# Transformer layer with rotary grouped-query attention and top-two mixture of experts

A Trainium2 kernel in raw Bass, and a series of changes to it. Each change is traced through the code, then its result is given.

The kernel normalizes the input, projects and rotates queries and keys, runs the routed expert products in slots of 128 rows, and then runs attention per group and projects the result back. At the test's shapes `NP` is 12, `SLOTS` is 39 (with `E` = 8), `STEPS` and `KT` are 8, and `G` is 8. The last `SHARED` slots also carry 32 score items, which find the row maxima of the first two half-groups: `pe` scores them into the three `mx_ps` areas, `act` takes a gain and `dve` takes the maxima. Each engine follows its own instruction stream, and counting semaphores order them: `gu_ready`, `silu_ready`, `act_ready`, `y_ready` and `y_copied` through a slot, `mx_scored`, `gain_ready` and `mx_taken` through the items. `sp` stores expert outputs with `store_y`, loads the query, key and maximum stacks, and later refills them in `period` as attention frees them.

## The inputs

The reference program's inputs, by name, type and shape:

~~~text
L0_attn_x: float32 [2, 1024, 256]
L0_attn_W_q: float32 [256, 256]
L0_attn_W_k: float32 [256, 64]
L0_attn_W_v: float32 [256, 64]
L0_attn_W_o: float32 [256, 256]
L0_ffn_Wr: float32 [256, 8]
L0_ffn_Wg: float32 [8, 256, 256]
L0_ffn_Wu: float32 [8, 256, 256]
L0_ffn_Wd: float32 [8, 256, 256]
~~~

## The kernel

This version passes the check below. Parts that the changes do not touch are left out, as marked.

~~~python
import math
from contextlib import ExitStack
import numpy as np
import concourse.bass as bass
from concourse import mybir
F32 = mybir.dt.float32
F32R = mybir.dt.float32r
BF16 = mybir.dt.bfloat16
I32 = mybir.dt.int32
U32 = mybir.dt.uint32
ALU = mybir.AluOpType
ACT = mybir.ActivationFunctionType
X_AXIS = mybir.AxisListType.X
P = 128
HD = 16
LN_EPS = 1e-5
CLAMP = 7.0
FAR = 3.0e38
def build(nc, x, w_q, w_k, w_v, w_o, w_r, w_g, w_u, w_d, cos_t, sin_t, out):
    B, S, D = x.shape
    C = D // P
    NH = w_q.shape[1] // HD
    KV = w_k.shape[1] // HD
    R = NH // KV
    E, _, F = w_g.shape
    NT = B * S // P
    ST_T = S // P
    G = B * KV
    HALF = S // 2
    KT = S // P
    QT = HALF // P
    TB = 4
    STACK = 4 * HD
    QUART = HALF // 2
    KCOLS = HALF + QUART
    SLOTS = 2 * NT + E - 1
    STEPS = R // 2 * QT
    TURN = 4
    NI = 4 * STEPS + 1
    NTAKEN = 3 * STEPS + 1
    NV = KV * HD + E
# ... lines 42 to 45 left out
    q_hl = nc.dram_tensor("q_hl", [B, NH, 2 * HD, S], F32, kind="Internal").ap()
    k_st = nc.dram_tensor("k_st", [B, KV, STACK, 2, KCOLS], F32, kind="Internal").ap()
    xn_d = nc.dram_tensor("xn_d", [NT * P, D], F32, kind="Internal").ap()
    rows_out = nc.dram_tensor("rows_out", [SLOTS * P, D], F32, kind="Internal").ap()
    with ExitStack() as ctx:
        def sb(name, shape, dt=F32):
            return ctx.enter_context(nc.sbuf_tensor(name, shape, dt))
        def sem(name):
            return ctx.enter_context(nc.semaphore(name))
# ... lines 55 to 57 left out
        KC = KV // 2
# ... lines 59 to 114 left out
        def in_spare(n, width):
            return spare[:, n * width:(n + 1) * width]
# ... lines 117 to 144 left out
        bank = [ctx.enter_context(nc.psum_tensor(f"bank{i}", [P, 1024], F32)) for i in range(4)]
        def half_bank(i):
            return bank[i // 2][:, 512 * (i % 2):512 * (i % 2) + 512]
# ... lines 148 to 162 left out
        def side(o, s):
            return o.rearrange("p (n d) -> p n d", d=32)[:, :, HD * s:HD * (s + 1)]
        x_loaded = [sem(f"x_loaded{k}") for k in range(4)]
        small_loaded = sem("small_loaded")
# ... lines 167 to 215 left out
        k_summed = sem("k_summed")
        ka_loaded = [sem(f"ka_loaded{p}") for p in range(2)]
        kb_loaded = [sem(f"kb_loaded{p}") for p in range(2)]
        v_staged = sem("v_staged")
        mx_scored = sem("mx_scored")
        mx_taken = sem("mx_taken")
        gain_ready = sem("gain_ready")
        neg_mx_ready = sem("neg_mx_ready")
# ... lines 224 to 237 left out
        BLOCKS = 2 * B
        PARTS = [(k, 2) for k in range(BLOCKS - 1)] + [(k, m) for k in range(BLOCKS) for m in range(2)] + [(BLOCKS - 1, 2)]
        NP = len(PARTS)
        VECTOR_COS = (3, 5, 7)
        AHEAD = 2
        def part_rows(q):
            return P if PARTS[q][1] < 2 else KV * HD
        def part_cols(q):
            return HALF if PARTS[q][1] < 2 else KCOLS
        def vector_cos(q):
            return PARTS[q][0] == BLOCKS - 1 or q in VECTOR_COS
        def projected(k, m):
            if k == BLOCKS - 1:
                return pj_ps[k][m]
            return xn_t[k][:, m, :] if m < 2 else rope_hi[k][:, 0:HALF].bitcast(F32)
        def stored_before(q):
            return sum(32 if PARTS[o][1] < 2 else 64 for o in range(q % 3, q, 3))
        SHARED = 21
        def shared_with(t):
            n = t - (SLOTS - SHARED)
            if n < 0:
                return []
            return list(range(4 * STEPS * n // SHARED, 4 * STEPS * (n + 1) // SHARED))
        def out_tiles(n):
            return (range(0, KT), range(KT, KT + QT), range(KT + QT, NT))[n]
        def first_use(k):
            return 4 * k + (k > 0)
        def scored(v, i):
            return NI * v + i + (1 if isinstance(v, int) and v == 0 and i < TURN else 0)
        def taken(v, n):
            return NTAKEN * v + n - 1 + (1 if isinstance(v, int) and v == 0 and n < TURN else 0)
        def took_a(k):
            return 3 * k + (2 if k else 1)
        def took_b1(k):
            return took_a(k) + 1
        def took_b0(k):
            return took_a(k) + 2
        block = ctx.enter_context(nc.Block())
        @block.sync
        def _(sp):
            for k in range(2 * B):
                sp.dma_start(xs[:, k * TB:(k + 1) * TB, :], xt[:, k * TB:(k + 1) * TB, :]).then_inc(x_loaded[k], 16)
            wo_rows = w_o.rearrange("(r c s d) n -> r s d c n", r=R, s=2, d=HD)
            with sp.Fori(0, E) as e:
                for c in range(C):
                    sp.dma_start(wgu[:, e, c, 0:F], w_g[e, c * P:(c + 1) * P, :]).then_inc(experts_loaded, 16)
                    sp.dma_start(wgu[:, e, c, F:2 * F], w_u[e, c * P:(c + 1) * P, :]).then_inc(experts_loaded, 16)
                    sp.dma_start(wdn[:, e, c, :], w_d[e, c * P:(c + 1) * P, :]).then_inc(experts_loaded, 16)
            for r in range(R):
                for s in range(2):
                    sp.dma_start(wo_s[32 * r + HD * s:32 * r + HD * (s + 1), :, :], wo_rows[r, s]).then_inc(wo_loaded, 16)
            def store_part(q):
                k, m = PARTS[q]
                n, done = q % 3, qk_stored[q % 3]
                b, cols = k // 2, slice(k % 2 * HALF, (k % 2 + 1) * HALF)
                sp.wait_ge(lo_ready, q + 1)
                if m < 2:
                    q_rows = q_hl[b, 8 * m:8 * m + 8, :, cols].rearrange("n (s d) q -> s n d q", s=2)
                    sp.dma_start(q_rows[0], rope_hi[n][:, 0:HALF].bitcast(F32)).then_inc(done, 16)
                    sp.dma_start(q_rows[1], rope_lo[n][:, 0:HALF].bitcast(F32)).then_inc(done, 16)
                else:
                    for j, half in enumerate((rope_hi, rope_hi, rope_lo, rope_lo)):
                        sp.dma_start(k_st[b, :, HD * j:HD * (j + 1), k % 2, :],
                                     half[n][0:KV * HD, :].bitcast(F32)).then_inc(done, 16)
            def store_y(t, i):
                sp.wait_ge(y_copied, t + 1)
                sp.dma_start(rows_out[bass.ts(t, P), :], y_s[i]).then_inc(y_stored[i], 16)
            for q in range(NP):
                store_part(q)
                if q >= 2:
                    store_y(q - 2, (q - 2) % 4)
            for t in range(NP - 2, NP):
                store_y(t, t % 4)
            def load_q(g, h, i, heads=(0, 1)):
                b, kv = g // KV, g % KV
                src = q_hl[b].rearrange("(r k) d q -> k d r q", k=KV)[kv][:, :, h * HALF:(h + 1) * HALF]
                for s in heads:
                    for j in range(2):
                        rows_from = STACK * s + 2 * HD * j
                        sp.dma_start(qs[i][rows_from:rows_from + 2 * HD, :, :].bitcast(F32),
                                     src[:, s::2, :]).then_inc(q_loaded[i], 16)
            def load_ka(g, p):
                src = k_st[g // KV, g % KV]
                sp.dma_start(ka[p][0:STACK, :, :].bitcast(F32), src[:, :, QUART:KCOLS]).then_inc(ka_loaded[p], 16)
                sp.dma_start(ka[p][STACK:P, :, :].bitcast(F32), src[:, :, 0:HALF]).then_inc(ka_loaded[p], 16)
            def load_kb(g, p):
                src = k_st[g // KV, g % KV]
                for s in range(2):
                    sp.dma_start(kb[p][STACK * s:STACK * (s + 1), :, :].bitcast(F32),
                                 src[:, :, 0:HALF]).then_inc(kb_loaded[p], 16)
            def load_m(i):
                for s in range(2):
                    for row, part in ((STACK * s, m_hi), (STACK * s + 1, m_lo)):
                        sp.dma_start(ms[i][row:row + 1, :, :].rearrange("o j (t c) -> o (j t) c", c=P).bitcast(F32),
                                     part[i][STEPS * s:STEPS * (s + 1), :].bitcast(F32)).then_inc(m_loaded[i], 16)
            for m in range(3):
                sp.wait_ge(qk_stored[m], stored_before(NP + m))
            for t in range(NP, SLOTS):
                if t == SLOTS - 7:
                    sp.wait_ge(mx_taken, taken(1, TURN))
                    load_m(0)
                n = t - NP
                if n == 0:
                    load_ka(0, 0)
                elif n in (1, 2, 3, 4):
                    load_q(0, (n - 1) // 2, (n - 1) // 2, [(n - 1) % 2])
                elif n == 5:
                    load_ka(1, 1)
                elif n == 6:
                    load_kb(0, 0)
                elif n in (7, 8, 9, 10):
                    load_q(1, (n - 7) // 2, 2 + (n - 7) // 2, [(n - 7) % 2])
                store_y(t, t % 4)
            def period(g, p, last):
                sp.wait_ge(st_ready, 2 * KT * 2 * g + 1)
                load_kb(g + 1, 1 - p)
                if not last:
                    sp.wait_ge(mx_scored, NI * (2 * g + 2) - 1)
                    load_ka(g + 2, p)
                for h in range(2):
                    u = 2 * g + h
                    sp.wait_ge(mx_taken, taken(u + 2, TURN))
                    load_m(1 - h)
                    if not last:
                        sp.wait_ge(st_ready, 2 * KT * (u + 1))
                        load_q(g + 2, h, 2 * p + h)
            with sp.Fori(0, G // 2 - 1) as j:
                for p in range(2):
                    period(2 * j + p, p, False)
            period(G - 2, 0, True)
            sp.wait_ge(mx_taken, taken(2 * G, 1))
            load_m(1)
            for t in range(NT):
                sp.wait_ge(fin_ready, t + 1)
                sp.dma_start(out_t[:, t, :], fin[t % 4]).then_inc(stored[t % 4], 16)
            for i in range(4):
                sp.wait_ge(stored[i], 16 * NT // 4)
        @block.gpsimd
        def _(pool):
# ... lines 377 to 407 left out
            def gather_rows(t):
                pool.indirect_dma_start(
                    out=rows[t % 4], out_offset=None, in_=xn_d[:, :],
                    in_offset=bass.IndirectOffsetOnAxis(ap=token_of[:, t:t + 1], axis=0)).then_inc(rows_loaded[t % 4], 16)
            def times_cos(q):
                (k, m), n, rows_q = PARTS[q], q % 3, part_rows(q)
                if not vector_cos(q):
                    pool.wait_ge(pj_copied, 3 * k + m + 1)
                    if q >= 3:
                        pool.wait_ge(hi_ready, q - 2)
                        pool.wait_ge(lo_ready, q - 2)
                    pool.tensor_tensor(rope_a[n][0:rows_q, 0:HALF], projected(k, m)[0:rows_q, :],
                                       cos_s[0:rows_q, k % 2 * HALF:(k % 2 + 1) * HALF], ALU.mult).then_inc(cos_done, 1)
            def times_sin(q):
                (k, m), n, rows_q = PARTS[q], q % 3, part_rows(q)
                pool.wait_ge(swapped, q + 1)
                pool.tensor_tensor(rope_b[n][0:rows_q, :], rope_b[n][0:rows_q, :],
                                   sin_s[0:rows_q, k % 2 * HALF:(k % 2 + 1) * HALF], ALU.mult).then_inc(sin_done, 1)
# ... lines 426 to 438 left out
            for t in range(4, SLOTS):
                pool.wait_ge(xt_ready, t - 3)
                gather_rows(t)
                q = t - 4 + AHEAD
                if q < NP:
                    if q >= 3:
                        times_cos(q)
                    times_sin(q)
            def stage_v(g, p):
                pool.tensor_copy(v_st[p][:, :, 0:HD],
                                 v_all[:, (g // KV) * ST_T:(g // KV + 1) * ST_T, (g % KV) * HD:(g % KV + 1) * HD]).then_inc(v_staged, 1)
# ... lines 450 to 470 left out
            MIX_UNITS = 12
# ... lines 472 to 489 left out
        def _(act):
            def by_chunk(w):
                return w.rearrange("(c p) n -> p c n", p=P)
            act.dma_start(wvr[:, :, 0:KV * HD], by_chunk(w_v)).then_inc(small_loaded, 16)
            act.dma_start(wvr[:, :, KV * HD:], by_chunk(w_r)).then_inc(small_loaded, 16)
# ... lines 495 to 498 left out
            def copy_columns(k):
                for c in range(C):
                    act.wait_ge(tr_ready, C * k + c + 1)
                    act.activation(xn_t[k][:, c, :], tr_ps[c], ACT.Copy).then_inc(xn_t_ready, 1)
                act.wait_ge(xn_ready, 2 * (k + 1))
                act.dma_start(xn_d[k * TB * P:(k + 1) * TB * P, :].rearrange("(t p) d -> p t d", p=P),
                              xn[:, k * TB:(k + 1) * TB, :]).then_inc(xn_stored, 16)
# ... lines 506 to 526 left out
            def high_part(q):
                n, rows_q = q % 3, part_rows(q)
                act.wait_ge(rope_done, q + 1)
                if q >= 3:
                    act.wait_ge(qk_stored[n], stored_before(q))
                act.activation(rope_hi[n][0:rows_q, 0:part_cols(q)], rope_a[n][0:rows_q, 0:part_cols(q)],
                               ACT.Copy).then_inc(hi_ready, 1)
            def take_gain(v, k):
                i = first_use(k)
                act.wait_ge(mx_scored, scored(v, i))
                act.activation(gain[k % 2], mx_ps[i % 3], ACT.Relu).then_inc(gain_ready, 1)
            def first_gains(items):
                for n in items:
                    if n % 2 == 0:
                        take_gain(n // (2 * STEPS), n // 2 % STEPS)
            def expert(t, i, first=False, last=False, beside=()):
                first_gains(beside[0:1])
                act.wait_ge(gu_ready, t + 1)
                act.activation(act_g[i], gu_ps[i][:, 0:F], ACT.Silu).then_inc(silu_ready, 1)
                if not last:
                    act.wait_ge(xt_ready, t + 2)
                    act.activation(rows_t[1 - i].rearrange("p c n -> p (c n)"), xt_ps[1 - i],
                                   ACT.Copy).then_inc(rows_t_ready, 1)
                if not first:
                    act.wait_ge(ht_ready, t)
                    act.activation(act_t[1 - i].rearrange("p c n -> p (c n)"), ht_ps[1 - i],
                                   ACT.Copy).then_inc(act_t_ready, 1)
                first_gains(beside[1:])
            act.wait_ge(xt_ready, 1)
            act.activation(rows_t[0].rearrange("p c n -> p (c n)"), xt_ps[0],
                           ACT.Copy).then_inc(rows_t_ready, 1)
            for q in range(AHEAD - 1):
                high_part(q)
            for t in range(NP):
                expert(t, t % 2, first=t == 0)
                if t + AHEAD - 1 < NP:
                    high_part(t + AHEAD - 1)
            for t in range(NP, SLOTS):
                expert(t, t % 2, last=t == SLOTS - 1, beside=shared_with(t))
            act.wait_ge(ht_ready, SLOTS)
            act.activation(act_t[(SLOTS - 1) % 2].rearrange("p c n -> p (c n)"), ht_ps[(SLOTS - 1) % 2],
                           ACT.Copy).then_inc(act_t_ready, 1)
            def exps(u, first=False, ahead=True):
                for kt in range(KT):
                    s = KT * u + kt
                    if not first or kt >= 2:
                        act.wait_ge(products_done, s - 1)
                    for j in range(2):
                        act.wait_ge(st_ready, 2 * s + j + 1)
                        act.activation(probs[kt % 2][:, 2 * j:2 * j + 2, :].rearrange("p r q -> p (r q)"),
                                       st_ps[j][:, :], ACT.Exp, scale=1.0 / math.sqrt(HD)).then_inc(exp_done, 1)
                    if ahead:
                        take_gain(u + 2, kt)
            exps(0, True)
            with act.Fori(1, 2 * G - 2) as u:
                exps(u)
            for u in range(2 * G - 2, 2 * G):
                exps(u, ahead=False)
        @block.vector
        def _(dve):
            dve.sem_inc(o_free, 1)
            for b in range(B):
                for h in range(2):
                    k = 2 * b + h
                    t0 = b * ST_T + h * TB
                    N_LN = 2
# ... lines 593 to 621 left out
            def link(ins):
                ins.then_inc(route, 1)
                n_route[0] += 1
                dve.wait_ge(route, n_route[0])
# ... lines 626 to 628 left out
            def pick(lg, k):
                link(nc.vector.tensor_reduce(top[:, k, :], lg[:, :, :], X_AXIS, ALU.max))
                link(nc.vector.tensor_tensor(cand[:, :, :], lg[:, :, :],
                                             top[:, k, :].unsqueeze(2).to_broadcast([P, NT, E]), ALU.is_ge))
                link(nc.vector.scalar_tensor_tensor(cand[:, :, :], cand[:, :, :], -float(E), numbers,
                                                    ALU.mult, ALU.add))
                link(nc.vector.tensor_reduce(choice[:, k, :], cand[:, :, :], X_AXIS, ALU.min))
                link(nc.vector.tensor_tensor(onehot[:, k, :, :], cand[:, :, :],
                                             choice[:, k, :].unsqueeze(2).to_broadcast([P, NT, E]), ALU.is_equal))
# ... lines 638 to 657 left out
            while step < E:
                a, z = cum[csrc] if step > 1 else n_tiles, cum[1 - csrc]
                nc.vector.tensor_copy(z[:, 0:step], a[:, 0:step])
                link(nc.vector.tensor_tensor(z[:, step:], a[:, step:], a[:, 0:E - step], ALU.add))
# ... lines 662 to 688 left out
            def rope_sum(q):
                if 1 <= q <= NP:
                    n, rows_q = (q - 1) % 3, part_rows(q - 1)
                    dve.wait_ge(cos_done, q)
                    dve.wait_ge(sin_done, q)
                    added = nc.vector.tensor_tensor(rope_a[n][0:rows_q, 0:HALF], rope_a[n][0:rows_q, 0:HALF],
                                                    rope_b[n][0:rows_q, :], ALU.add)
                    if PARTS[q - 1][1] < 2:
                        added.then_inc(rope_done, 1)
                    else:
                        added.then_inc(k_summed, 1)
                        dve.wait_ge(k_summed, sum(PARTS[o][1] == 2 for o in range(q)))
                        nc.vector.tensor_tensor(rope_a[n][0:rows_q, HALF:KCOLS], rope_a[n][0:rows_q, 0:QUART],
                                                rope_a[n][0:rows_q, QUART:HALF], ALU.subtract).then_inc(rope_done, 1)
            def rope_step(q):
                if 2 <= q <= NP + 1:
                    n, rows_q = (q - 2) % 3, part_rows(q - 2)
                    dve.wait_ge(hi_ready, q - 1)
                    dve.wait_ge(rope_done, q - 1)
                    if q >= 5:
                        dve.wait_ge(qk_stored[n], stored_before(q - 2))
                    cols_q = part_cols(q - 2)
                    nc.vector.tensor_tensor(rope_lo[n][0:rows_q, 0:cols_q], rope_a[n][0:rows_q, 0:cols_q],
                                            rope_hi[n][0:rows_q, 0:cols_q].bitcast(F32), ALU.subtract).then_inc(lo_ready, 1)
                if q < NP:
                    (k, m), n, rows_q = PARTS[q], q % 3, part_rows(q)
                    if k < BLOCKS - 1:
                        dve.wait_ge(pj_copied, 3 * k + m + 1)
                    else:
                        dve.wait_ge(pj_ready, 3 * k + m + 1)
                    if q >= 3:
                        dve.wait_ge(rope_done, q - 2)
                    nc.vector.stream_shuffle(rope_b[n][0:rows_q, :], projected(k, m)[0:rows_q, :],
                                             [d ^ 1 for d in range(32)]).then_inc(swapped, 1)
                    if vector_cos(q):
                        dve.wait_ge(hi_ready, q - 2)
                        dve.wait_ge(lo_ready, q - 2)
                        nc.vector.tensor_tensor(rope_a[n][0:rows_q, 0:HALF], projected(k, m)[0:rows_q, :],
                                                cos_s[0:rows_q, k % 2 * HALF:(k % 2 + 1) * HALF], ALU.mult).then_inc(cos_done, 1)
# ... lines 728 to 742 left out
            def take_a(v, h, k):
                i = first_use(k) + 1
                dve.wait_ge(mx_scored, scored(v, i))
                nc.vector.reduce_max(mx[h][:, STEPS + k, 0:1], mx_ps[i % 3], axis=X_AXIS).then_inc(mx_taken, 1)
            def take_b(v, h, k):
                i = first_use(k) + 2
                dve.wait_ge(mx_scored, scored(v, i))
                nc.vector.reduce_max(mx[h][:, STEPS + k, 1:2], mx_ps[i % 3], axis=X_AXIS).then_inc(mx_taken, 1)
                dve.wait_ge(mx_scored, scored(v, i + 1))
                dve.wait_ge(gain_ready, STEPS * v + k + 1)
                nc.vector.tensor_tensor_reduce(larger, mx_ps[(i + 1) % 3], gain[k % 2], scale=1.0, scalar=-FAR,
                                               op0=ALU.add, op1=ALU.max,
                                               accum_out=mx[h][:, k, 0:1]).then_inc(mx_taken, 1)
            def join_maxima(v, h):
                dve.wait_ge(mx_taken, taken(v, NTAKEN))
                nc.vector.tensor_reduce(neg_mx[:, :], mx[h][:, :, :], X_AXIS, ALU.max, negate=True).then_inc(neg_mx_ready, 1)
            def split_maxima(v, h, i, sent):
                dve.wait_ge(mx_scored, i)
                if sent is not None:
                    dve.wait_ge(m_loaded[h], sent)
                turned = mx_ps[TURN % 3][0:R * QT, 0:P]
                nc.vector.tensor_copy(m_hi[h][:, :], turned).then_inc(m_hi_ready, 1)
                dve.wait_ge(m_hi_ready, v + 1)
                nc.vector.tensor_tensor(m_lo[h][:, :], turned, m_hi[h][:, :].bitcast(F32), ALU.subtract).then_inc(mx_taken, 1)
            def first_max(n):
                v, k = n // (2 * STEPS), n // 2 % STEPS
                if n % 2 == 0:
                    take_a(v, v, k)
                else:
                    take_b(v, v, k)
                    if v and k == 0:
                        split_maxima(0, 0, scored(1, TURN), None)
                    if k == STEPS - 1:
                        join_maxima(v, v)
            def expert(t, i):
                dve.wait_ge(silu_ready, t + 1)
                nc.vector.tensor_scalar(act_g[i], act_g[i], CLAMP, -CLAMP, ALU.min, ALU.max).then_inc(clip_done, 1)
                dve.wait_ge(clip_done, t + 1)
                nc.vector.tensor_tensor(act_h[i], gu_ps[i][:, F:2 * F], act_g[i], ALU.mult).then_inc(act_ready, 1)
            def take_y(t, q, i, stores, y=None):
                dve.wait_ge(y_ready, t + 1)
                if stores is not None:
                    dve.wait_ge(y_stored[q], stores)
                nc.vector.tensor_copy(y_s[q], y_ps[i] if y is None else y).then_inc(y_copied, 1)
            for t in range(NP):
                expert(t, t % 2)
                if t >= 2:
                    take_y(t - 2, (t - 2) % 4, t % 2, 16 * ((t - 2) // 4) if t >= 6 else None)
                rope_sum(t + AHEAD)
                rope_step(t + AHEAD)
            for t in range(NP, SLOTS):
                todo = shared_with(t)
                for n in todo[0:1]:
                    first_max(n)
                expert(t, t % 2)
                for n in todo[1:]:
                    first_max(n)
                take_y(t - 2, (t - 2) % 4, t % 2, 16 * ((t - 2) // 4))
            for t in range(SLOTS - 2, SLOTS):
                take_y(t, t % 4, t % 2, 16 * (t // 4), last_y_ps if t == SLOTS - 1 else None)
            def turn_output(u, first=False):
                dve.wait_ge(products_done, KT * (u + 1))
                if not first:
                    dve.wait_ge(divided, u)
                nc.vector.transpose(o_q, o_ps).then_inc(o_free, 1)
            def invert_sums(u):
                dve.wait_ge(o_free, u + 2)
                nc.vector.reciprocal(rden[:, :], o_q.rearrange("p (n d) -> p n d", d=32)[:, :, HD]).then_inc(rden_ready, 1)
            def turn_back(g, h):
                dve.wait_ge(divided, 2 * g + h + 1)
                dve.wait_ge(o_t_free, g + h)
                nc.vector.transpose(o_t[h], o_n[h]).then_inc(attn_ready, 1)
            def group(g, p, first=False):
                for h in range(2):
                    u = 2 * g + h
                    begun = first and h == 0
                    for k in range(STEPS):
# ... lines 820 to 827 left out
                        if k == 0:
                            split_maxima(u + 1, 1 - h, scored(u + 2, TURN), None if begun else 64 * (g + h))
                    turn_output(u, first and h == 0)
            for g in range(G - 1):
# ... lines 832 to 836 left out
            def finish(n):
                for t in out_tiles(n):
                    dve.wait_ge(wo_ready, t + 1)
                    if t >= 4:
                        dve.wait_ge(stored[t % 4], 16 * (t // 4))
                    nc.vector.tensor_tensor(fin[t % 4], wo_ps[t % 3][:, 0:D], xs[:, t, :], ALU.add).then_inc(fin_ready, 1)
# ... lines 843 to 858 left out
        def _(pe):
            mm = nc.tensor.matmul
            pe.wait_ge(pool_made, 5)
            def columns(k):
                pe.wait_ge(xn_ready, 2 * (k + 1))
                for c in range(C):
                    if k:
                        pe.wait_ge(xn_t_ready, C * (k - 1) + c + 1)
                    for j in range(TB):
                        last = nc.tensor.transpose(tr_ps[c][:, j * P:(j + 1) * P],
                                                   xn[:, k * TB + j, c * P:(c + 1) * P], ident[:, :])
                    last.then_inc(tr_ready, 1)
# ... lines 871 to 881 left out
            def queries_keys(k, parts=(0, 1, 2)):
                for m in parts:
                    rows_m = (P, P, KV * HD)[m]
                    if k >= 2:
                        pe.wait_ge(pj_copied, 3 * (k - 2) + m + 1)
                    for c in range(C):
                        last = mm(pj_ps[k][m][0:rows_m, :], wqk[:, c, m * P:m * P + rows_m], xn_t[k][:, c, :],
                                  start=(c == 0), stop=(c == C - 1))
                    last.then_inc(pj_ready, 1)
# ... lines 891 to 907 left out
            def score_first(v, q, p, k, ready=None):
                i, j, rows = first_use(k), k // QT, slice(k % QT * P, (k % QT + 1) * P)
                if ready is not None:
                    pe.wait_ge(mx_taken, ready)
                low, high = mx_ps[i % 3], mx_ps[(i + 1) % 3]
                mm(low.rearrange("p (c n) -> p c n", c=2), qs[q][0:STACK, j, rows], ka[p][0:STACK, :, QUART:HALF],
                   start=True, stop=True).then_inc(mx_scored, 1)
                mm(high.rearrange("p (c n) -> p c n", c=2), qs[q][STACK:P, j, rows], ka[p][STACK:P, :, 0:QUART],
                   start=True, stop=True).then_inc(mx_scored, 1)
            def score_second(v, q, p, k, ready):
                i, j, rows = first_use(k) + 2, k // QT, slice(k % QT * P, (k % QT + 1) * P)
                if ready is not None:
                    pe.wait_ge(mx_taken, ready)
                pe.wait_ge(gain_ready, STEPS * v + k + 1)
                high, low = mx_ps[i % 3], mx_ps[(i + 1) % 3]
                mm(high.rearrange("p (c n) -> p c n", c=2), qs[q][STACK:P, j, rows], ka[p][STACK:P, :, QUART:HALF],
                   start=True, stop=True).then_inc(mx_scored, 1)
                mm(low.rearrange("p (c n) -> p c n", c=2), qs[q][0:STACK, j, rows], ka[p][0:STACK, :, 0:QUART],
                   start=True, stop=True).then_inc(mx_scored, 1)
            def before_first(v, k):
                if k == 0:
                    return taken(v, 0)
                return taken(v, took_b0(0) if k == 1 else took_b1(k - 1))
            def before_second(v, k):
                if k == 0:
                    return taken(v, 0)
                return taken(v, TURN if k == 1 else took_b0(k - 1))
            def turn_maxima(v, ready):
                pe.wait_ge(neg_mx_ready, v + 1)
                pe.wait_ge(mx_taken, ready)
                nc.tensor.transpose(mx_ps[TURN % 3][0:R * QT, 0:P], neg_mx[:, :], ident[:, :]).then_inc(mx_scored, 1)
            def first_max(n):
                v, k = n // (2 * STEPS), n // 2 % STEPS
                if n % (2 * STEPS) == 0:
                    pe.wait_ge(q_loaded[v], 64)
                if n % 2 == 0:
                    score_first(v, v, 0, k, before_first(v, k) if v or k else None)
                else:
                    score_second(v, v, 0, k, before_second(v, k) if v or k else None)
                    if v and k == 0:
                        turn_maxima(0, taken(1, took_a(0)))
            expert_reg = [pe.alloc_register(f"expert{i}") for i in range(4)]
            def load_expert(t, i):
                pe.reg_load(expert_reg[i], slot_ei[0:1, bass.ds(t, 1)])
            def expert_of(i):
                return pe.snap(expert_reg[i], min_val=0, max_val=E - 1)
            def to_columns(t, i):
                for c in range(C):
                    last = nc.tensor.transpose(xt_ps[i % 2][:, c * P:(c + 1) * P], rows[i][:, c * P:(c + 1) * P], ident[:, :])
                last.then_inc(xt_ready, 1)
            def gate_up(t, i):
                e = expert_of(i)
                pe.wait_ge(rows_t_ready, t + 1)
                for c in range(C):
                    last = mm(gu_ps[i % 2][:, :], rows_t[i % 2][:, c, :], wgu[:, e, c, :], start=(c == 0), stop=(c == C - 1))
                last.then_inc(gu_ready, 1)
            def act_columns(t, i, reused=True):
                pe.wait_ge(act_ready, t + 1)
                if reused:
                    pe.wait_ge(act_t_ready, t)
                for c in range(C):
                    last = nc.tensor.transpose(ht_ps[i % 2][:, c * P:(c + 1) * P], act_h[i % 2][:, c * P:(c + 1) * P], ident[:, :])
                last.then_inc(ht_ready, 1)
            def down(t, i, reused, y=None):
                e = expert_of(i)
                if reused:
                    pe.wait_ge(y_copied, t)
                pe.wait_ge(act_t_ready, t + 1)
                for c in range(C):
                    last = mm(y_ps[i % 2] if y is None else y, act_t[i % 2][:, c, :], wdn[:, e, c, :], start=(c == 0), stop=(c == C - 1))
                last.then_inc(y_ready, 1)
            def expert(t, i, loads, first=False, last=False, beside=()):
                def products(n):
                    for x in n:
                        first_max(x)
                products(beside[0:1])
                gate_up(t, i)
                if not last:
                    load_expert(t + 1, (i + 1) % 4)
                if not first:
                    act_columns(t - 1, i - 1, not isinstance(t, int) or t >= 2)
                if not last:
                    pe.wait_ge(rows_loaded[(i + 1) % 4], loads)
                    to_columns(t + 1, (i + 1) % 4)
                products(beside[1:])
                if not isinstance(t, int) or t >= 2:
                    down(t - 2, (i - 2) % 4, not isinstance(t, int) or t >= 3)
            pe.wait_ge(experts_known, 1)
            load_expert(0, 0)
            pe.wait_ge(experts_loaded, 16 * 3 * C * E)
            pe.wait_ge(rows_loaded[0], 16)
            to_columns(0, 0)
            for t in range(NP):
                expert(t, t % 4, 16 * ((t + 1) // 4 + 1), first=t == 0)
            pe.wait_ge(stacks_padded, 5)
            for t in range(NP, SLOTS):
                if t == SLOTS - SHARED:
                    pe.wait_ge(ka_loaded[0], 32)
                expert(t, t % 4, 16 * ((t + 1) // 4 + 1), last=t == SLOTS - 1, beside=shared_with(t))
            act_columns(SLOTS - 1, (SLOTS - 1) % 4)
            down(SLOTS - 2, (SLOTS - 2) % 4, True)
            down(SLOTS - 1, (SLOTS - 1) % 4, False, last_y_ps)
            def scores(q, v, p, kt, s, j):
                if s is not None:
                    pe.wait_ge(exp_done, 2 * (s - 1) + j + 1)
                out = [st_ps[j][:, i * HALF:(i + 1) * HALF] for i in range(2)]
                half = [slice(STACK * i, STACK * (i + 1)) for i in range(2)]
                keys = slice(kt % QT * P, (kt % QT + 1) * P)
                for i in range(2):
                    mm(out[i], ones_r[half[i], :], ms[v][half[i], j, :], start=True, stop=False)
                for i in range(2):
                    last = mm(out[i], kb[p][half[i], kt // QT, keys], qs[q][half[i], j, :], start=False, stop=True)
                last.then_inc(st_ready, 1)
            def values(p, kt, s, u):
                pe.wait_ge(exp_done, 2 * (s + 1))
                if kt == 0:
                    pe.wait_ge(o_free, u + 1)
                for r in range(R):
                    last = mm(o_ps[32 * r:32 * (r + 1), :], v_st[p][:, kt, :], probs[kt % 2][:, r, :],
                              start=(kt == 0), stop=(kt == KT - 1))
                last.then_inc(products_done, 1)
            pe.wait_ge(kb_loaded[0], 32)
            pe.wait_ge(m_loaded[0], 64)
            scores(0, 0, 0, 0, None, 0)
            pe.wait_ge(y_copied, SLOTS)
            scores(0, 0, 0, 0, None, 1)
            def project_tile(t, chunks):
                for c in chunks:
                    if c == 0:
                        if t >= 3:
                            pe.wait_ge(fin_ready, t - 2)
                        if t == 0:
                            pe.wait_ge(wo_loaded, 16 * 2 * R)
                            pe.wait_ge(o_t_free, 2 + 2 * (G - 2) // 2)
                            pe.wait_ge(mx_taken, taken(2 * G, 1))
                    if c == KC - 1 and t == KT:
                        pe.wait_ge(attn_ready, G - 1)
# ... lines 1045 to 1050 left out
            def project(n, kt):
                jobs = [(t, c) for t in out_tiles(n) for c in range(KC)]
                for t, c in jobs[len(jobs) * kt // KT:len(jobs) * (kt + 1) // KT]:
                    project_tile(t, [c])
            def group(g, p, last):
                for h in range(2):
                    u = 2 * g + h
                    ahead = 2 * (1 - p) + h
                    for kt in range(KT):
                        s = KT * u + kt
                        if not last:
                            if kt == 0:
                                pe.wait_ge(q_loaded[ahead], 64 * ((g - p) // 2 + p) + 64)
                                if h == 0:
                                    pe.wait_ge(ka_loaded[1 - p], 32 * ((g - p) // 2 + p) + 32)
                            score_first(u + 2, ahead, 1 - p, kt, before_first(u + 2, kt))
                        if last and h == 0 and kt == 0:
                            turn_maxima(u + 1, taken(u + 2, 0))
                        if kt == KT - 1 and h == 0:
                            pe.wait_ge(m_loaded[1], 64 * (g + 1))
                        if kt == KT - 1 and h == 1 and not last:
                            pe.wait_ge(kb_loaded[1 - p], 32 * ((g - p) // 2 + p) + 32)
                            pe.wait_ge(m_loaded[0], 64 * (g + 2))
                        for j in range(2):
                            if kt < KT - 1:
                                scores(2 * p + h, h, p, kt + 1, s + 1, j)
                            elif h == 0:
                                scores(2 * p + 1, 1, p, 0, s + 1, j)
                            elif not last:
                                scores(2 * (1 - p), 0, 1 - p, 0, s + 1, j)
                        if not last:
                            score_second(u + 2, ahead, 1 - p, kt, before_second(u + 2, kt))
                            if kt == 0:
                                turn_maxima(u + 1, taken(u + 2, took_a(0)))
                        if last:
                            project(h, kt)
                        if h == 0 and kt == 0:
                            pe.wait_ge(v_staged, g + 1)
                        values(p, kt, s, u)
            with pe.Fori(0, G // 2 - 1) as j:
                for p in range(2):
                    group(2 * j + p, p, False)
# ... lines 1093 to 1097 left out
            for t in out_tiles(2):
                project_tile(t, [1] if t in early else [0, 1])
def rope_tables(seq):
    half = HD // 2
    freqs = (np.float32(1.0) / np.power(np.float32(10000.0), np.arange(half, dtype=np.float32) / np.float32(half))).astype(np.float32)
    angles = np.arange(seq, dtype=np.float32)[:, None] * freqs[None, :]
    dims = np.arange(P) % HD
    sign = np.where(dims % 2 == 0, -1.0, 1.0).astype(np.float32)
    cos_t = np.cos(angles)[:, dims // 2].T
    sin_t = np.sin(angles)[:, dims // 2].T * sign[:, None]
    return np.ascontiguousarray(cos_t, np.float32), np.ascontiguousarray(sin_t, np.float32)
NAMES = ["L0_attn_x", "L0_attn_W_q", "L0_attn_W_k", "L0_attn_W_v", "L0_attn_W_o",
         "L0_ffn_Wr", "L0_ffn_Wg", "L0_ffn_Wu", "L0_ffn_Wd"]
def kernel(**inputs):
    import concourse.bacc as bacc
    from concourse.bass_utils import run_bass_kernel_spmd
    nc = bacc.Bacc("TRN2", target_bir_lowering=False, num_devices=1)
    arrays = {f"in_{n}": np.ascontiguousarray(inputs[n]) for n in NAMES}
    seq = arrays["in_L0_attn_x"].shape[1]
    arrays["rope_cos"], arrays["rope_sin"] = rope_tables(seq)
    args = [nc.dram_tensor(n, a.shape, F32, kind="ExternalInput").ap() for n, a in arrays.items()]
    out = nc.dram_tensor("out", arrays["in_L0_attn_x"].shape, F32, kind="ExternalOutput").ap()
    build(nc, *args, out)
    r = run_bass_kernel_spmd(nc, [arrays], core_ids=[0])
    return r.results[0]["out"]
~~~

## The check

Each version is built for the chip and then run in the instruction-level simulator with its race detector on. The run must end, and the outputs must be finite and agree with the reference within bounds. A version can fail by a data race (a PSUM bank conflict among them), a semaphore race, a deadlock, NaN or inf, wrong values, a read of memory that it has not written, or a refusal by the build. The simulator fills memory that was never written with NaN and refuses most reads of bytes that still belong to an earlier tile.

## Change 1, to the kernel above

~~~diff
--- before.py
+++ after.py
@@ -252,11 +252,9 @@
             return xn_t[k][:, m, :] if m < 2 else rope_hi[k][:, 0:HALF].bitcast(F32)
         def stored_before(q):
             return sum(32 if PARTS[o][1] < 2 else 64 for o in range(q % 3, q, 3))
-        SHARED = 21
+        SHARED = 15
         def shared_with(t):
             n = t - (SLOTS - SHARED)
-            if n < 0:
-                return []
             return list(range(4 * STEPS * n // SHARED, 4 * STEPS * (n + 1) // SHARED))
         def out_tiles(n):
             return (range(0, KT), range(KT, KT + QT), range(KT + QT, NT))[n]
@@ -308,10 +306,10 @@
                     store_y(q - 2, (q - 2) % 4)
             for t in range(NP - 2, NP):
                 store_y(t, t % 4)
-            def load_q(g, h, i, heads=(0, 1)):
+            def load_q(g, h, i):
                 b, kv = g // KV, g % KV
                 src = q_hl[b].rearrange("(r k) d q -> k d r q", k=KV)[kv][:, :, h * HALF:(h + 1) * HALF]
-                for s in heads:
+                for s in range(2):
                     for j in range(2):
                         rows_from = STACK * s + 2 * HD * j
                         sp.dma_start(qs[i][rows_from:rows_from + 2 * HD, :, :].bitcast(F32),
@@ -332,21 +330,23 @@
                                      part[i][STEPS * s:STEPS * (s + 1), :].bitcast(F32)).then_inc(m_loaded[i], 16)
             for m in range(3):
                 sp.wait_ge(qk_stored[m], stored_before(NP + m))
-            for t in range(NP, SLOTS):
-                if t == SLOTS - 7:
-                    sp.wait_ge(mx_taken, taken(1, TURN))
-                    load_m(0)
-                n = t - NP
-                if n == 0:
-                    load_ka(0, 0)
-                elif n in (1, 2, 3, 4):
-                    load_q(0, (n - 1) // 2, (n - 1) // 2, [(n - 1) % 2])
-                elif n == 5:
-                    load_ka(1, 1)
-                elif n == 6:
-                    load_kb(0, 0)
-                elif n in (7, 8, 9, 10):
-                    load_q(1, (n - 7) // 2, 2 + (n - 7) // 2, [(n - 7) % 2])
+            load_ka(0, 0)
+            for h in range(2):
+                load_q(0, h, h)
+            load_ka(1, 1)
+            load_kb(0, 0)
+            for h in range(2):
+                load_q(1, h, 2 + h)
+            with sp.Fori(NP // 4, SLOTS // 4 - 2) as j:
+                for i in range(4):
+                    store_y(4 * j + i, i)
+            for t in range(4 * (SLOTS // 4 - 2), SLOTS - 9):
+                store_y(t, t % 4)
+            for t in range(SLOTS - 9, SLOTS - 5):
+                store_y(t, t % 4)
+            sp.wait_ge(mx_taken, taken(1, TURN))
+            load_m(0)
+            for t in range(SLOTS - 5, SLOTS):
                 store_y(t, t % 4)
             def period(g, p, last):
                 sp.wait_ge(st_ready, 2 * KT * 2 * g + 1)
@@ -540,9 +540,9 @@
                     if n % 2 == 0:
                         take_gain(n // (2 * STEPS), n // 2 % STEPS)
             def expert(t, i, first=False, last=False, beside=()):
-                first_gains(beside[0:1])
                 act.wait_ge(gu_ready, t + 1)
                 act.activation(act_g[i], gu_ps[i][:, 0:F], ACT.Silu).then_inc(silu_ready, 1)
+                first_gains(beside[0:1])
                 if not last:
                     act.wait_ge(xt_ready, t + 2)
                     act.activation(rows_t[1 - i].rearrange("p c n -> p (c n)"), xt_ps[1 - i],
@@ -561,7 +561,10 @@
                 expert(t, t % 2, first=t == 0)
                 if t + AHEAD - 1 < NP:
                     high_part(t + AHEAD - 1)
-            for t in range(NP, SLOTS):
+            with act.Fori(NP // 2, (SLOTS - SHARED) // 2) as j:
+                for i in range(2):
+                    expert(2 * j + i, i)
+            for t in range(SLOTS - SHARED, SLOTS):
                 expert(t, t % 2, last=t == SLOTS - 1, beside=shared_with(t))
             act.wait_ge(ht_ready, SLOTS)
             act.activation(act_t[(SLOTS - 1) % 2].rearrange("p c n -> p (c n)"), ht_ps[(SLOTS - 1) % 2],
@@ -790,14 +793,18 @@
                     take_y(t - 2, (t - 2) % 4, t % 2, 16 * ((t - 2) // 4) if t >= 6 else None)
                 rope_sum(t + AHEAD)
                 rope_step(t + AHEAD)
-            for t in range(NP, SLOTS):
+            with dve.Fori(NP // 4, (SLOTS - SHARED) // 4) as j:
+                for i in range(4):
+                    expert(4 * j + i, i % 2)
+                    take_y(4 * j + i - 2, (i + 2) % 4, i % 2, 16 * (j - 1 if i < 2 else j))
+            for t in range(SLOTS - SHARED, SLOTS):
                 todo = shared_with(t)
                 for n in todo[0:1]:
                     first_max(n)
                 expert(t, t % 2)
+                take_y(t - 2, (t - 2) % 4, t % 2, 16 * ((t - 2) // 4))
                 for n in todo[1:]:
                     first_max(n)
-                take_y(t - 2, (t - 2) % 4, t % 2, 16 * ((t - 2) // 4))
             for t in range(SLOTS - 2, SLOTS):
                 take_y(t, t % 4, t % 2, 16 * (t // 4), last_y_ps if t == SLOTS - 1 else None)
             def turn_output(u, first=False):
@@ -980,8 +987,8 @@
                 def products(n):
                     for x in n:
                         first_max(x)
+                gate_up(t, i)
                 products(beside[0:1])
-                gate_up(t, i)
                 if not last:
                     load_expert(t + 1, (i + 1) % 4)
                 if not first:
@@ -989,9 +996,10 @@
                 if not last:
                     pe.wait_ge(rows_loaded[(i + 1) % 4], loads)
                     to_columns(t + 1, (i + 1) % 4)
-                products(beside[1:])
+                products(beside[1:2])
                 if not isinstance(t, int) or t >= 2:
                     down(t - 2, (i - 2) % 4, not isinstance(t, int) or t >= 3)
+                products(beside[2:])
             pe.wait_ge(experts_known, 1)
             load_expert(0, 0)
             pe.wait_ge(experts_loaded, 16 * 3 * C * E)
@@ -999,10 +1007,12 @@
             to_columns(0, 0)
             for t in range(NP):
                 expert(t, t % 4, 16 * ((t + 1) // 4 + 1), first=t == 0)
+            with pe.Fori(NP // 4, (SLOTS - SHARED) // 4) as j:
+                for i in range(4):
+                    expert(4 * j + i, i, 16 * (j + 1 + (i + 1) // 4))
             pe.wait_ge(stacks_padded, 5)
-            for t in range(NP, SLOTS):
-                if t == SLOTS - SHARED:
-                    pe.wait_ge(ka_loaded[0], 32)
+            pe.wait_ge(ka_loaded[0], 32)
+            for t in range(SLOTS - SHARED, SLOTS):
                 expert(t, t % 4, 16 * ((t + 1) // 4 + 1), last=t == SLOTS - 1, beside=shared_with(t))
             act_columns(SLOTS - 1, (SLOTS - 1) % 4)
             down(SLOTS - 2, (SLOTS - 2) % 4, True)
~~~

The change sets `SHARED` to 15, rolls the slots from `NP` onwards into `Fori` loops on four engines, issues the attention loads together, and moves score work relative to `gate_up`, `down` and `take_y`. Two things are to be checked: whether the loops and the ranges after them cover every slot exactly once, and whether the new orders of `products`, `first_gains`, `first_max` and `take_y` leave no circular wait.

With `SLOTS` = 39, `SLOTS - SHARED` is 24. The `act` loop runs j = 6..11 in pairs, and the `dve` and `pe` loops run j = 3..5 in fours: slots 12..23 on each. `range(SLOTS - SHARED, SLOTS)` adds 24..38. On `sp`, `Fori(3, 7)` stores 12..27, and the ranges store 28..29, 30..33 and 34..38. Each slot runs once.

`shared_with` gives two items per slot, and three in slots 31 and 38. An even item awaits `mx_taken` at most through the item before it; an odd one at most through two before it, plus its gain. `act` takes the first gain after Silu, whose `gu_ready` `pe` has already raised. A second item needs at most `todo[0]`, taken before `take_y`.

`dve` takes later items after `take_y(t - 2, ...)`, which needs `down(t - 2, ...)`; `pe` runs that before `products(beside[2:])`. So in slot 31 item 15 can be taken, and item 16 follows. In slot 38 item 31 needs item 29, the slot's first, and item 30's gain. Item 17's `turn_maxima` needs item 16, one slot earlier. No circle forms.

Verdict: it passes the check.

Result: the version passed the check.

## Change 2, on top of change 1

~~~diff
--- before.py
+++ after.py
@@ -252,9 +252,11 @@
             return xn_t[k][:, m, :] if m < 2 else rope_hi[k][:, 0:HALF].bitcast(F32)
         def stored_before(q):
             return sum(32 if PARTS[o][1] < 2 else 64 for o in range(q % 3, q, 3))
-        SHARED = 15
+        SHARED = 21
         def shared_with(t):
             n = t - (SLOTS - SHARED)
+            if n < 0:
+                return []
             return list(range(4 * STEPS * n // SHARED, 4 * STEPS * (n + 1) // SHARED))
         def out_tiles(n):
             return (range(0, KT), range(KT, KT + QT), range(KT + QT, NT))[n]
~~~

The change raises `SHARED` from 15 to 21 and makes `shared_with` return an empty list for slots before the shared range. Two things are to be checked: whether the `Fori` loops on `act`, `dve` and `pe` each end at the slot where `range(SLOTS - SHARED, SLOTS)` begins, and whether `load_m(0)` on `sp` still follows the `mx_taken` count that marks `m_hi[0]` and `m_lo[0]` written.

With `SLOTS` = 39, `SLOTS - SHARED` falls from 24 to 18. `act.Fori(6, 9)` in pairs covers slots 12..17. For `dve` and `pe`, 18 // 4 is 4, so each loop makes one pass, slots 12..15, and the next range starts at 18. Both skip slots 16 and 17, which `act` still runs.

On `sp`, `load_m(0)` awaits `mx_taken` 28, which item 17 would add in slot 29. The store of slot 33 ahead of it needs `dve` slot 37, so that order fits.

The gap decides. After slot 15, `gu_ready` is 16, and 17 `to_columns` calls let `act` raise `rows_t_ready` to 17. `pe` enters `gate_up` for slot 18 and waits for 19. `act` would add the 18th only after Silu of slot 16, which waits for `gu_ready` >= 17, and the blocked `gate_up` is what would raise it. `products` stands behind `gate_up`, so `mx_scored` stays 0 while `dve` waits for 2 in `take_a`. `sp` stops at `y_copied` >= 15, because `dve` stands ahead of its next `take_y`. The outputs `dve` skips, 14 and 15, are a second fault.

Verdict: it deadlocks.

Result: the version deadlocked.

~~~text
DeadlockException: Deadlock detected!
simulate(): machine quiescent with 9 timeline(s) still parked — deadlock:
  Core 0: ACT waits for PE, PE waits for ACT.
  The program has branches, so an instruction said to be still to come may never run.
  Core 0: ACT is stuck at I-1256 (Activation, kernel.py:546): gu_ready (Sem148) is 16 and must be >= 17. PE I-4312 (Matmult, kernel.py:971) would add 1, but comes 3 instructions after I-7444, where PE is stuck; 20 more instructions would add to it.
  Core 0: PE is stuck at I-7444 (FusedRegOps, just before kernel.py:971): rows_t_ready (Sem147) is 17 and must be >= 19. ACT I-1260 (Activation, kernel.py:550) adds 1 on each pass of its loop, and ACT is stuck in that loop at I-1256; 21 more instructions would add to it.
[cut]
~~~

## Change 3, on top of change 1

~~~diff
--- before.py
+++ after.py
@@ -252,9 +252,11 @@
             return xn_t[k][:, m, :] if m < 2 else rope_hi[k][:, 0:HALF].bitcast(F32)
         def stored_before(q):
             return sum(32 if PARTS[o][1] < 2 else 64 for o in range(q % 3, q, 3))
-        SHARED = 15
+        SHARED = 21
         def shared_with(t):
             n = t - (SLOTS - SHARED)
+            if n < 0:
+                return []
             return list(range(4 * STEPS * n // SHARED, 4 * STEPS * (n + 1) // SHARED))
         def out_tiles(n):
             return (range(0, KT), range(KT, KT + QT), range(KT + QT, NT))[n]
@@ -306,10 +308,10 @@
                     store_y(q - 2, (q - 2) % 4)
             for t in range(NP - 2, NP):
                 store_y(t, t % 4)
-            def load_q(g, h, i):
+            def load_q(g, h, i, heads=(0, 1)):
                 b, kv = g // KV, g % KV
                 src = q_hl[b].rearrange("(r k) d q -> k d r q", k=KV)[kv][:, :, h * HALF:(h + 1) * HALF]
-                for s in range(2):
+                for s in heads:
                     for j in range(2):
                         rows_from = STACK * s + 2 * HD * j
                         sp.dma_start(qs[i][rows_from:rows_from + 2 * HD, :, :].bitcast(F32),
@@ -540,9 +542,9 @@
                     if n % 2 == 0:
                         take_gain(n // (2 * STEPS), n // 2 % STEPS)
             def expert(t, i, first=False, last=False, beside=()):
+                first_gains(beside[0:1])
                 act.wait_ge(gu_ready, t + 1)
                 act.activation(act_g[i], gu_ps[i][:, 0:F], ACT.Silu).then_inc(silu_ready, 1)
-                first_gains(beside[0:1])
                 if not last:
                     act.wait_ge(xt_ready, t + 2)
                     act.activation(rows_t[1 - i].rearrange("p c n -> p (c n)"), xt_ps[1 - i],
@@ -561,10 +563,7 @@
                 expert(t, t % 2, first=t == 0)
                 if t + AHEAD - 1 < NP:
                     high_part(t + AHEAD - 1)
-            with act.Fori(NP // 2, (SLOTS - SHARED) // 2) as j:
-                for i in range(2):
-                    expert(2 * j + i, i)
-            for t in range(SLOTS - SHARED, SLOTS):
+            for t in range(NP, SLOTS):
                 expert(t, t % 2, last=t == SLOTS - 1, beside=shared_with(t))
             act.wait_ge(ht_ready, SLOTS)
             act.activation(act_t[(SLOTS - 1) % 2].rearrange("p c n -> p (c n)"), ht_ps[(SLOTS - 1) % 2],
@@ -793,18 +792,14 @@
                     take_y(t - 2, (t - 2) % 4, t % 2, 16 * ((t - 2) // 4) if t >= 6 else None)
                 rope_sum(t + AHEAD)
                 rope_step(t + AHEAD)
-            with dve.Fori(NP // 4, (SLOTS - SHARED) // 4) as j:
-                for i in range(4):
-                    expert(4 * j + i, i % 2)
-                    take_y(4 * j + i - 2, (i + 2) % 4, i % 2, 16 * (j - 1 if i < 2 else j))
-            for t in range(SLOTS - SHARED, SLOTS):
+            for t in range(NP, SLOTS):
                 todo = shared_with(t)
                 for n in todo[0:1]:
                     first_max(n)
                 expert(t, t % 2)
-                take_y(t - 2, (t - 2) % 4, t % 2, 16 * ((t - 2) // 4))
                 for n in todo[1:]:
                     first_max(n)
+                take_y(t - 2, (t - 2) % 4, t % 2, 16 * ((t - 2) // 4))
             for t in range(SLOTS - 2, SLOTS):
                 take_y(t, t % 4, t % 2, 16 * (t // 4), last_y_ps if t == SLOTS - 1 else None)
             def turn_output(u, first=False):
@@ -987,8 +982,8 @@
                 def products(n):
                     for x in n:
                         first_max(x)
+                products(beside[0:1])
                 gate_up(t, i)
-                products(beside[0:1])
                 if not last:
                     load_expert(t + 1, (i + 1) % 4)
                 if not first:
@@ -996,10 +991,9 @@
                 if not last:
                     pe.wait_ge(rows_loaded[(i + 1) % 4], loads)
                     to_columns(t + 1, (i + 1) % 4)
-                products(beside[1:2])
+                products(beside[1:])
                 if not isinstance(t, int) or t >= 2:
                     down(t - 2, (i - 2) % 4, not isinstance(t, int) or t >= 3)
-                products(beside[2:])
             pe.wait_ge(experts_known, 1)
             load_expert(0, 0)
             pe.wait_ge(experts_loaded, 16 * 3 * C * E)
@@ -1007,12 +1001,10 @@
             to_columns(0, 0)
             for t in range(NP):
                 expert(t, t % 4, 16 * ((t + 1) // 4 + 1), first=t == 0)
-            with pe.Fori(NP // 4, (SLOTS - SHARED) // 4) as j:
-                for i in range(4):
-                    expert(4 * j + i, i, 16 * (j + 1 + (i + 1) // 4))
             pe.wait_ge(stacks_padded, 5)
-            pe.wait_ge(ka_loaded[0], 32)
-            for t in range(SLOTS - SHARED, SLOTS):
+            for t in range(NP, SLOTS):
+                if t == SLOTS - SHARED:
+                    pe.wait_ge(ka_loaded[0], 32)
                 expert(t, t % 4, 16 * ((t + 1) // 4 + 1), last=t == SLOTS - 1, beside=shared_with(t))
             act_columns(SLOTS - 1, (SLOTS - 1) % 4)
             down(SLOTS - 2, (SLOTS - 2) % 4, True)
~~~

The change sets `SHARED` to 21, unrolls the later slots on `act`, `dve` and `pe`, and puts each slot's first score item ahead of its expert work, while `sp` keeps its `Fori` loop. Two things are to be checked: whether the item order on `pe`, `act` and `dve` leaves no circular wait, and whether the `store_y` sequence and the `mx_taken` wait on `sp` fit the new schedule.

Thirty-two items over 21 slots give one or two per slot, from item 0 in slot 18 to items 30 and 31 in slot 38. `pe` runs its first item, `gate_up`, `act_columns`, `to_columns`, its second item, then `down`. An even item awaits `mx_taken` at most through the item before it; an odd one at most through two before it, plus its gain, but item 17's `turn_maxima` needs item 16. A second item thus needs at most the first's take or gain, and `dve` and `act` do those ahead of their `silu_ready` and `gu_ready` waits. `todo[1:]` stands before `take_y`, as the second item stands before `down`. No circle forms.

On `sp` the attention loads precede `Fori(3, 7)`, which stores slots 12..27; the ranges store 28..29 and 30..33. Storing slot 33 needs `y_copied` 34, made in `dve` slot 35. `taken(1, TURN)` is 28, reached by item 17 in slot 29 when `m_lo[0]` is written, so the wait holds nothing back. Slots 34..38 follow. `take_y` of slot 37 needs `y_stored[1]` at 144: nine stores ending with slot 33, all ahead of that wait.

Verdict: it passes the check.

Result: the version passed the check.

## Change 4, to the kernel above

~~~diff
--- before.py
+++ after.py
@@ -795,9 +795,9 @@
                 for n in todo[0:1]:
                     first_max(n)
                 expert(t, t % 2)
+                take_y(t - 2, (t - 2) % 4, t % 2, 16 * ((t - 2) // 4))
                 for n in todo[1:]:
                     first_max(n)
-                take_y(t - 2, (t - 2) % 4, t % 2, 16 * ((t - 2) // 4))
             for t in range(SLOTS - 2, SLOTS):
                 take_y(t, t % 4, t % 2, 16 * (t // 4), last_y_ps if t == SLOTS - 1 else None)
             def turn_output(u, first=False):
@@ -989,9 +989,10 @@
                 if not last:
                     pe.wait_ge(rows_loaded[(i + 1) % 4], loads)
                     to_columns(t + 1, (i + 1) % 4)
-                products(beside[1:])
+                products(beside[1:2])
                 if not isinstance(t, int) or t >= 2:
                     down(t - 2, (i - 2) % 4, not isinstance(t, int) or t >= 3)
+                products(beside[2:])
             pe.wait_ge(experts_known, 1)
             load_expert(0, 0)
             pe.wait_ge(experts_loaded, 16 * 3 * C * E)
@@ -999,10 +1000,12 @@
             to_columns(0, 0)
             for t in range(NP):
                 expert(t, t % 4, 16 * ((t + 1) // 4 + 1), first=t == 0)
+            with pe.Fori(NP // 4, (SLOTS - SHARED) // 4) as j:
+                for i in range(4):
+                    expert(4 * j + i, i, 16 * (j + 1 + (i + 1) // 4))
             pe.wait_ge(stacks_padded, 5)
-            for t in range(NP, SLOTS):
-                if t == SLOTS - SHARED:
-                    pe.wait_ge(ka_loaded[0], 32)
+            pe.wait_ge(ka_loaded[0], 32)
+            for t in range(SLOTS - SHARED, SLOTS):
                 expert(t, t % 4, 16 * ((t + 1) // 4 + 1), last=t == SLOTS - 1, beside=shared_with(t))
             act_columns(SLOTS - 1, (SLOTS - 1) % 4)
             down(SLOTS - 2, (SLOTS - 2) % 4, True)
~~~

The change moves `take_y` ahead of `first_max` for `todo[1:]`, splits `products(beside[1:])` around `down`, and rolls the tensor engine's slots before the shared range into a `Fori` loop. Two things are to be checked: whether `take_y` and `down` can each proceed given the score items now placed around them, and whether the `pe` loop and `range(SLOTS - SHARED, SLOTS)` together run every slot from `NP`.

`shared_with` spreads 32 items over 21 slots, one or two each, so `beside[2:]` is empty and `down` keeps its place after the second item. That item awaits `mx_taken` at most through the item before it, which `dve` takes as `todo[0]`, ahead of `take_y`. `take_y` awaits `y_ready`, which `down` raises. Both can proceed.

`SLOTS - SHARED` is 39 - 21 = 18. `pe.Fori(NP // 4, (SLOTS - SHARED) // 4)` is `Fori(3, 4)`: one pass, slots 12..15. The range after it starts at 18, so `pe` skips slots 16 and 17, which `act` and `dve` still run.

After slot 15, `gu_ready` is 16, and 17 `to_columns` calls let `act` bring `rows_t_ready` to 17. In slot 18 `pe` scores item 0, then `gate_up` waits for `rows_t_ready` >= 19. `act` in slot 16 waits for `gu_ready` >= 17 before Silu, and its next `rows_t` copy stands behind that. The blocked `gate_up` is what would raise `gu_ready`. `dve` waits for `silu_ready` >= 17, `y_copied` stays 14, and `sp` needs 15. Every one of them is stuck.

Verdict: it deadlocks.

Result: the version deadlocked.

~~~text
DeadlockException: Deadlock detected!
simulate(): machine quiescent with 19 timeline(s) still parked — deadlock:
  core 0 I-1254: parked on SemWait { wait: SyncWait { sync_type: semaphore, id: 148, ant_name: Some("gu_ready"), wait_mode: sem_ge_imm, wait_value: Some(17), wait_reg: None }, receive_overhead_ns: 8 }
  core 0 I-1256: parked on DeviceAcquire { device: Engine { engine: Activation, component: WAIT_STAGE }, role: OTHER, parts: DeviceParts { mask: 65535, mode: 0 } }
  core 0 I-1258: parked on DeviceAcquire { device: Engine { engine: Activation, component: WAIT_STAGE }, role: OTHER, parts: DeviceParts { mask: 65535, mode: 0 } }
  core 0 I-1260: parked on DeviceAcquire { device: Engine { engine: Activation, component: WAIT_STAGE }, role: OTHER, parts: DeviceParts { mask: 65535, mode: 0 } }
[cut]
~~~
